# A change to a kernel

A Trainium2 kernel in raw Bass for eight cores. Each change is traced through the code before it is run; then its result is given, and at the end why.

## The inputs

From the reference program:

~~~python
kernel_name = 'mk_seq_postln_d1_jaxref_1024_49daa0'
def setup_inputs(seed: int = 0):
    np.random.seed(seed)
    _w = jnp.asarray
    def _L0_attn_setup():
        import jax, jax.numpy as jnp
        import numpy as np
        HEADS = 16
        EPS = 1e-06
        key = jax.random.key(seed)
        k0, k1, k2, k3, k4 = jax.random.split(key, 5)
        b, t, dim = (2, 2048, 1024)
        scale = 0.02
        return {'hidden_states': jax.random.normal(k0, (b, t, dim), dtype=jnp.float32), 'Wq': jax.random.normal(k1, (dim, dim), dtype=jnp.float32) * scale, 'Wk': jax.random.normal(k2, (dim, dim), dtype=jnp.float32) * scale, 'Wv': jax.random.normal(k3, (dim, dim), dtype=jnp.float32) * scale, 'Wo': jax.random.normal(k4, (dim, dim), dtype=jnp.float32) * scale}
    _L0_attn_in = _L0_attn_setup()
    def _L0_ffn_setup():
        import jax, jax.numpy as jnp
        import numpy as np
        B, S, IN, OUT = (4, 8192, 1024, 1024)
        EPS = 1e-06
        def _xla_quantized_matmul(x2d, weight_q, weight_scale):
            amax = jnp.max(jnp.abs(x2d), axis=-1, keepdims=True)
            x_scale = jnp.maximum(amax, EPS) / 127.0
            x_q = jnp.clip(jnp.round(x2d / x_scale), -128, 127).astype(jnp.int8)
            acc = jax.lax.dot_general(x_q, weight_q, (((1,), (1,)), ((), ())), preferred_element_type=jnp.int32)
            return acc.astype(jnp.float32) * x_scale * weight_scale[None, :]
        key = jax.random.key(seed)
        k1, k2, k3, k4 = jax.random.split(key, 4)
        x = jax.random.normal(k1, (B, S, IN), dtype=jnp.float32)
        weight_q = jax.random.randint(k2, (OUT, IN), -128, 128, dtype=jnp.int32).astype(jnp.int8)
        weight_scale = jax.random.uniform(k3, (OUT,), dtype=jnp.float32, minval=0.001, maxval=0.01)
        bias = jax.random.normal(k4, (OUT,), dtype=jnp.float32) * 0.01
        return {'x': x, 'weight_q': weight_q, 'weight_scale': weight_scale, 'bias': bias}
    _L0_ffn_in = _L0_ffn_setup()
    _d = {
        "L0_attn_hidden_states": _L0_attn_in["hidden_states"],
        "L0_attn_Wq": _L0_attn_in["Wq"],
        "L0_attn_Wk": _L0_attn_in["Wk"],
        "L0_attn_Wv": _L0_attn_in["Wv"],
        "L0_attn_Wo": _L0_attn_in["Wo"],
        "L0_ffn_weight_q": _L0_ffn_in["weight_q"],
        "L0_ffn_weight_scale": _L0_ffn_in["weight_scale"],
        "L0_ffn_bias": _L0_ffn_in["bias"],
    }
    _x0 = _d["L0_attn_hidden_states"]
    _d["L0_attn_hidden_states"] = jax.random.normal(jax.random.fold_in(jax.random.key(seed), 1), (8, 2048, 1024), dtype=_x0.dtype)
    del _x0
    return _d
~~~

## The kernel

This version passes the check below. Parts that the changes do not touch are left out, as marked.

~~~python
import contextlib
import numpy as np
import concourse.bass as bass
import concourse.mybir as mybir
from concourse.bass_utils import run_bass_kernel_spmd
F32 = mybir.dt.float32
F16 = mybir.dt.float16
I8 = mybir.dt.int8
AF = mybir.ActivationFunctionType
ALU = mybir.AluOpType
AX = mybir.AxisListType
NCORES = 8
T = 2048
D = 1024
H = 16
NT = T // 128
NCH = D // 128
NP = H // 2
QC = T // 512
GROUPS = ((0, 0, 512), (1, 0, 512), (2, 0, 512), (3, 0, 256), (3, 256, 256))
def group_of(t):
    return t // 4 if t < 12 else 3 + (t - 12) // 2
RSQRT2 = 0.7071067811865476
QSCALE = 0.125
EPS_Z = 1e-6
EPS_LN = 1e-5
HMAGIC = 1536.0
INV1024 = 1.0 / 1024.0
INV127 = 1.0 / 127.0
NU = 4
LOOK = 3
NB = 6
STEP_US = 0.86
SLOT_US = 0.215
QRING = 8
NX1 = 4
WRING = 7
VB = 130
VROW = NP * VB
SUM_DOWN = 2.0 ** -11
class Sem:
    def __init__(self, handle, name):
        self.h = handle
        self.n = 0
        self.name = name
class Prog:
    ENGINES = ("sync", "gpsimd", "tensor", "scalar", "vector")
    def __init__(self, nc, stack):
        self.nc = nc
        self.stack = stack
        self.q = {e: [] for e in self.ENGINES}
        self.passed = {}
        self.done = {e: self.sem("done_" + e) for e in ("gpsimd", "tensor", "scalar", "vector")}
    def sem(self, name):
        return Sem(self.stack.enter_context(self.nc.semaphore(name)), name)
    def _queue(self, eng, fn, waits, sem, k):
        todo = []
        for tok in waits:
            if tok is None:
                continue
            s, v = tok
            key = (eng, s.name)
            if v <= 0 or self.passed.get(key, 0) >= v:
                continue
            self.passed[key] = v
            todo.append((s, v))
        self.q[eng].append((todo, fn, sem, k))
    def op(self, eng, fn, waits=(), inc=True):
        s = self.done[eng]
        self._queue(eng, fn, waits, s if inc else None, 1)
        if inc:
            s.n += 1
        return (s, s.n)
    def dma(self, eng, fn, sem, waits=()):
        self._queue(eng, fn, waits, sem, 16)
        sem.n += 16
        return (sem, sem.n)
    def emit(self):
        def play(eng, todo):
            for waits, fn, sem, k in todo:
                for s, v in waits:
                    eng.wait_ge(s.h, v)
                inst = fn(eng)
                if sem is not None:
                    inst.then_inc(sem.h, k)
# ... lines 86 to 91 left out
def build_nc():
    nc = bass.Bass("TRN2", target_bir_lowering=False,
                   dynamic_dma_scratch_size=4096)
    d_xtok = nc.dram_tensor("x_tok", [T, D], F32, kind="ExternalInput").ap()
    d_xT = nc.dram_tensor("xT", [QC, 128, NCH * 512], F32, kind="ExternalInput").ap()
    d_wq = nc.dram_tensor("wq", [NP, 128, D], F32, kind="ExternalInput").ap()
    d_wk = nc.dram_tensor("wk", [NP, 128, D], F32, kind="ExternalInput").ap()
    d_wv = nc.dram_tensor("wv", [2, 128, NCH * 512], F32, kind="ExternalInput").ap()
    d_wo = nc.dram_tensor("wo", [2, 128, NCH * 512], F32, kind="ExternalInput").ap()
    d_wf = nc.dram_tensor("wf", [2, 128, NCH * 512], I8, kind="ExternalInput").ap()
    d_wsb = nc.dram_tensor("wsb", [128, D], F32, kind="ExternalInput").ap()
    d_biasb = nc.dram_tensor("biasb", [128, D], F32, kind="ExternalInput").ap()
    d_cst = nc.dram_tensor("cst", [128, 1216], F16, kind="ExternalInput").ap()
    d_out = nc.dram_tensor("out", [T, D], F32, kind="ExternalOutput").ap()
    d_z = nc.dram_tensor("zscr", [NB, 1024], F32, kind="Internal").ap()
    ctx = contextlib.ExitStack()
    P = Prog(nc, ctx)
    place = [4224]
    def sb(name, cols, dt, at=None, parts=128):
        size = cols * {F32: 4, F16: 2, I8: 1}[dt]
        if at is None:
            at = place[0]
            place[0] += (size + 31) // 32 * 32
        return nc.alloc_sbuf_tensor_at(name, [parts, cols], dt, offset=at)
# ... lines 116 to 129 left out
    osb = [sb(f"osb{i}", 1024, F32) for i in range(2)] + x1
# ... lines 131 to 135 left out
    biasb = sb("biasb_sb", D, F32)
    bs = [sb(f"bs{i}", VROW, F16) for i in range(2)]
    cst = sb("cst_sb", 1216, F16)
    consts = sb("consts", 8, F32)
    zg = [sb(f"zg{i}", 16, F32, parts=64) for i in range(NB)]
    ones = sb("ones", 128, F16)
    bsz = sb("bsz", 128, F16)
# ... lines 143 to 145 left out
    sel, fold, step = cst[:, 384:576], cst[:, 576:704], cst[:, 704:1216]
# ... lines 147 to 151 left out
    def st(i):
        return lambda a, b: stat[:, i * NT + a: i * NT + b]
    (S1a, S1b, SQ, MX, MN, M1, V1, MSQ, XS, RQ, S2, MM2, D1, S2a, S2b, SQ2) = [
        st(i) for i in range(16)]
    ps = [ctx.enter_context(nc.psum_tensor(f"ps{i}", [128, 1024], F32)) for i in range(2)]
    oab = ctx.enter_context(nc.psum_tensor("oab", [128, 1024], F32))
    fb = [ctx.enter_context(nc.psum_tensor(f"fb{i}", [128, 512], F32)) for i in range(2)]
    sem_c = {}
    tok_c = {}
    def load_c(name, dst, src, waits=()):
        sem_c[name] = P.sem("c_" + name)
        tok_c[name] = P.dma("sync", lambda e: e.dma_start(dst[:, :], src), sem_c[name], waits)
    P.op("vector", lambda e: e.memset(consts[:, 0:1], RSQRT2), inc=False)
    P.op("vector", lambda e: e.memset(consts[:, 1:2], EPS_LN), inc=False)
    vx_ones = vx[:, :].rearrange("p (b g) -> p b g", g=VB)[:, :, 64:66]
    P.op("vector", lambda e: e.memset(ones[:, :], 1.0), inc=False)
    t_const = P.op("vector", lambda e: e.memset(vx_ones, 1.0))
    tok_x = {}
    def xs(c, fi, a=0, b=512):
        return slot[x_slot[c]][:, fi * 512 + a: fi * 512 + b]
    def load_x(c, i, waits=()):
        s = P.sem(f"x{c}_{i}")
        a, b = i * 1024, (i + 1) * 1024
        tok_x[(c, 2 * i)] = tok_x[(c, 2 * i + 1)] = P.dma("gpsimd", lambda e: e.dma_start(
            slot[x_slot[c]][:, a:b], d_xT[c, :, a:b]), s, waits)
    tok_w = {}
    def load_wqk(name, dst, src, j):
        s = P.sem(f"{name}{j}")
        tok_w[(0, name, j)] = tok_w[(1, name, j)] = P.dma("gpsimd", lambda e: e.dma_start(
            dst[:, j * D:(j + 1) * D], src[j]), s)
# ... lines 182 to 186 left out
    def here():
        return (P.done["tensor"], P.done["tensor"].n)
    def load_ring(waits=()):
# ... lines 190 to 192 left out
        before = None
# ... lines 194 to 201 left out
        tok_w[ring_order[i]] = P.dma("gpsimd", lambda e: e.dma_start(
            wr[:, k * D:(k + 1) * D], src), sem_ring[k], [before] + list(waits))
    def load_w2(name, dst, src, half, i, waits=()):
        s = P.sem(f"{name}{half}_{i}")
        a, b = i * 1024, (i + 1) * 1024
        o = half * NCH * 512
        tok_w[(name, half, 2 * i)] = tok_w[(name, half, 2 * i + 1)] = P.dma(
            "gpsimd", lambda e: e.dma_start(dst[:, o + a: o + b], src[half, :, a:b]), s, waits)
    load_wqk("wk", wk, d_wk, 0)
    for i in range(4):
# ... lines 212 to 214 left out
    bank = {"n": 0, "free": [None, None], "at": [fb[0][:, :], fb[1][:, :]]}
    def take():
        i = bank["n"] % len(bank["at"])
        bank["n"] += 1
        run_until(lambda: not callable(bank["free"][i]))
        return bank["at"][i], i, bank["free"][i]
    def mm8(out, pairs, waits, box, per=2):
        n = len(pairs)
        for i, (lhs, rhs, w) in enumerate(pairs):
            tok = P.op("tensor", lambda e, lhs=lhs, rhs=rhs, i=i: e.matmul(
                out, lhs, rhs, start=(i == 0), stop=(i == n - 1)),
                list(w) + (list(waits) if i == 0 else []), inc=(i == n - 1))
            if i == n - 1:
                box.append(tok)
            if i % per == per - 1:
                yield per
# ... lines 231 to 240 left out
        bk, bi, free = take()
# ... lines 242 to 265 left out
        bk, bi, free = take()
# ... lines 267 to 275 left out
        base = kt * VROW + half * 4 * VB
# ... lines 277 to 279 left out
        tok = P.op("vector", lambda e: e.tensor_copy(dst[:, :, 66:130], src[:, :, 1, :]))
        evac_v[(c, tt, half)] = tok
        bank["free"][bi] = tok
    t_bs = {}
    def block_sums(c, part):
        for a, b in [((0, 3 * VB), (3 * VB, 6 * VB), (6 * VB, 8 * VB))[part]]:
            bk, bi, free = take()
            waits = [free, tok_c["cst"], t_const] + [evac_v[(c, tt, half)] for tt in range(4)
                                                     for half in range(2)]
            for j in range(4):
                kt = 4 * c + j
                tok = P.op("tensor", lambda e, j=j, kt=kt, bk=bk, a=a, b=b: e.matmul(
                    bk[:, 0:b - a], sel[:, 63 - j:191 - j], vx[:, kt * VROW + a: kt * VROW + b],
                    start=(j == 0), stop=(j == 3 and c == 0)), waits, inc=(j == 3 and c == 0))
                waits = []
                if j % 2:
                    yield 2
            if c:
                tok = P.op("tensor", lambda e, bk=bk, a=a, b=b: e.matmul(
                    bk[:, 0:b - a], fold, bs[(c - 1) % 2][:, a:b], start=False, stop=True),
                    [t_bs[c - 1]])
            dst = bs[c % 2]
            t = P.op("vector", lambda e, bk=bk, a=a, b=b: e.tensor_copy(dst[:, a:b], bk[:, 0:b - a]),
                     [tok, t_oconst.get(c - 2)])
            t = P.op("vector", lambda e, bk=bk, a=a, b=b: e.tensor_tensor(
                dst[64:128, a:b], bk[64:128, 0:b - a], dst[64:128, a:b], ALU.subtract), [t])
            bank["free"][bi] = t
        if part == 2:
            t_bs[c] = t
    t_oconst = {}
    clock = {"now": 0.0, "n": 0}
    later = []
    def at(delay, fn):
        later.append((clock["now"] + delay, clock["n"], fn))
        clock["n"] += 1
        later.sort(key=lambda x: x[:2])
    def run_later():
        while later and later[0][0] <= clock["now"]:
            later.pop(0)[2]()
    def run_until(there):
        while not there():
            clock["now"] = max(clock["now"], later[0][0])
            later.pop(0)[2]()
    t_u = {}
    t_sq = {}
    t_o = {}
    t_s = {}
    t_oev = [None, None]
    t_buf = {}
    t_norm = {}
    t_last = {}
    sem_zg = [P.sem(f"zg{i}") for i in range(NB)]
    sem_zs = [P.sem(f"zs{i}") for i in range(NB)]
    sem_zb = [P.sem(f"zb{i}") for i in range(NB)]
    sem_mv = [P.sem(f"mv{i}") for i in range(NB)]
    t_ofree = {}
    def u_tiles(c, first, width):
        per = 512 // width
        whole = 4 * c + first // 128
        out = [([(kt + i, 0, width, i * width) for i in range(per)], 512, 0) for kt in range(0, whole, per)]
        if width == 512:
            out.append(([(whole, 0, 512, 0)], 512, 128))
            out.append(([(whole + 2, 256, 256, 0)], 256, 128))
            out.append(([(whole + 3, 384, 128, 0), (whole + 1, 128, 384, 128)], 512, 256))
        else:
            out.append(([(whole + 1, 128, 128, 0), (whole, 0, 256, 128)], 384, 256))
        return out
    gu = [0]
    def attention(grp):
        c, first, width = GROUPS[grp]
        seq = []
        for p in range(NP):
            tiles = u_tiles(c, first, width)
            for i, (subs, cols, diag) in enumerate(tiles):
                seq.append((p, i, len(tiles), subs, cols, diag, gu[0]))
                gu[0] += 1
        def scores(p, i, n, subs, cols, diag, g):
            pt = ps[g % 2]
            s = (c * NP + p) % QRING
            waits = [t_sq.get(g - 2), evac_q[(c, p)]]
            for k, (kt, qo, w, col) in enumerate(subs):
                waits.append(evac_k[(kt // 4, p)])
                for ab in range(2):
                    r = ab * 64
                    last = ab == 1 and k == len(subs) - 1
                    tok = P.op("tensor", lambda e, r=r, kt=kt, qo=qo, w=w, col=col, ab=ab: e.matmul(
                        pt[:, ab * 512 + col: ab * 512 + col + w],
                        kT[r:r + 64, p * T + kt * 128: p * T + (kt + 1) * 128],
                        qT[r:r + 64, s * 512 + first + qo: s * 512 + first + qo + w],
                        start=True, stop=True, tile_position=(r, 0)), waits, inc=last)
                    waits = []
            t_s[g] = tok
            if i == n - 1:
                t_slast[c * NP + p] = tok
            u = ub[g % NU]
            src = pt[:, :].rearrange("p (a w) -> p a w", a=2)[:, :, 0:cols]
            dst = u[:, :].rearrange("p (a w) -> p a w", a=2)[:, :, 0:cols]
            tok = P.op("scalar", lambda e: e.activation(dst, src, AF.Square, bias=c_rs, scale=RSQRT2),
                       [t_s[g], t_o.get(g - NU), t_const])
            t_sq[g] = tok
            if diag:
                ud = u[:, :].rearrange("p (a w) -> p a w", a=2)[:, :, 0:diag]
                def mask():
                    t_u[g] = P.op("vector", lambda e: e.scalar_tensor_tensor(
                        ud, ud, 0.5, tri2[:, None, 0:diag].broadcast_to([128, 2, diag]),
                        ALU.add, ALU.mult), [t_sq[g], tok_c["cst"]])
                at(1.0, mask)
            else:
                t_u[g] = tok
        def outputs(p, i, n, subs, cols, diag, g):
            u = ub[g % NU]
            run_until(lambda: g in t_u)
            waits = [t_u[g]]
            final = grp * NP + p == len(GROUPS) * NP - 1
            if i == 0:
                for ab in range(2):
                    base = p * VB + ab * 2
                    t_oconst[c] = P.op("tensor", lambda e, ab=ab, base=base: e.matmul(
                        oab[:, ab * 512: ab * 512 + width], bs[c % 2][:, base: base + 128], step[:, first:first + width],
                        start=True, stop=False), [t_oev[ab], t_bs[c], t_const])
            if final and i == 0:
                t = P.op("vector", lambda e: e.tensor_copy(
                    bsz[:, :], bs[c % 2][:, 64:65].broadcast_to([128, 128])), [t_bs[c]])
                for ab in range(2):
                    P.op("tensor", lambda e, ab=ab: e.matmul(
                        oab[:, ab * 512 + width: ab * 512 + 2 * width], bsz[:, :],
                        step[:, first:first + width], start=False, stop=False), [t], inc=False)
            for k, (kt, qo, w, col) in enumerate(subs):
                for ab in range(2):
                    base = kt * VROW + p * VB + ab * 2
                    last = ab == 1 and k == len(subs) - 1
                    tok = P.op("tensor", lambda e, base=base, qo=qo, w=w, col=col, ab=ab, k=k: e.matmul(
                        oab[:, ab * 512 + qo: ab * 512 + qo + w],
                        vx[:, base: base + 128],
                        u[:, ab * 512 + col: ab * 512 + col + w],
                        start=False, stop=(i == n - 1 and k == len(subs) - 1 and not final)),
                        waits + [evac_v[(kt // 4, kt % 4, p // 4)]], inc=last)
                    waits = []
                    if final:
                        tok = P.op("tensor", lambda e, qo=qo, w=w, col=col, ab=ab, k=k: e.matmul(
                            oab[:, ab * 512 + width + qo: ab * 512 + width + qo + w], ones[:, :],
                            u[:, ab * 512 + col: ab * 512 + col + w],
                            start=False, stop=(i == n - 1 and k == len(subs) - 1)), [], inc=last)
            t_o[g] = tok
            if i == n - 1:
                if final:
                    finish_last(grp * NP + p, p, tok)
                else:
                    finish(grp * NP + p, p, tok)
        def finish_last(k, p, tok):
            b = k % 2
            run_until(lambda: t_buf[b][0] in t_norm)
            w = [tok, t_norm[t_buf[b][0]]]
            for q0 in range(0, width, 128):
                zb = rzb[b][:, q0:q0 + 128]
                P.op("vector", lambda e, zb=zb, q0=q0: e.tensor_scalar(
                    zb[0:64, :], oab[0:64, width + q0: width + q0 + 128], EPS_Z, None, ALU.add),
                    w, inc=False)
                w = []
                t = P.op("vector", lambda e, zb=zb, q0=q0: e.tensor_scalar(
                    zb[64:128, :], oab[64:128, 512 + width + q0: 512 + width + q0 + 128],
                    EPS_Z, None, ALU.add))
                t = P.op("vector", lambda e, zb=zb: e.reciprocal(zb, zb), [t])
                so = slot[o_slot[c]][:, p * 512 + first + q0: p * 512 + first + q0 + 128]
                P.op("vector", lambda e, so=so, zb=zb, q0=q0: e.tensor_tensor(
                    so[0:64, :], oab[0:64, q0:q0 + 128], zb[0:64, :], ALU.mult), [t], inc=False)
                t_last[4 * c + (first + q0) // 128] = t_norm[k] = P.op(
                    "vector", lambda e, so=so, zb=zb, q0=q0: e.tensor_tensor(
                        so[64:128, :], oab[64:128, 512 + q0: 512 + q0 + 128], zb[64:128, :], ALU.mult))
            t_oev[0] = t_oev[1] = t_norm[k]
        def finish(k, p, tok):
            b = k % (NB if grp == 0 else 2)
            w32 = width // 32
            before = t_buf.get(b)
            if before:
                run_until(lambda: before[0] in t_norm)
                before = t_norm[before[0]]
            t_buf[b] = (k,)
            t_oev[0] = P.op("scalar", lambda e: e.copy(osb[b][:, 0:width], oab[:, 0:width]),
                            [tok, before])
            t_oev[1] = P.op("vector", lambda e: e.tensor_copy(
                osb[b][:, 512:512 + width], oab[:, 512:512 + width]),
                            [tok, before])
            P.dma("sync", lambda e: e.dma_start(zg[b][0:32, 0:w32], osb[b][64:65, 0:width]),
                  sem_zg[b], [t_oev[0], before])
            tz = P.dma("sync", lambda e: e.dma_start(
                zg[b][32:64, 0:w32], osb[b][62:63, 512:512 + width]),
                       sem_zg[b], [t_oev[1]])
            tm = P.dma("sync", lambda e: e.dma_start(
                osb[b][64:128, 0:width], osb[b][64:128, 512:512 + width]), sem_mv[b], [tz])
            def invert():
                t = P.op("vector", lambda e: e.tensor_scalar(
                    zg[b][:, 0:w32], zg[b][:, 0:w32], EPS_Z, None, ALU.add), [tz])
                t = P.op("vector", lambda e: e.reciprocal(zg[b][:, 0:w32], zg[b][:, 0:w32]), [t])
                ts = P.dma("sync", lambda e: e.dma_start(d_z[b, 0:2 * width], zg[b][:, 0:w32]), sem_zs[b],
                           [t, before])
                P.dma("sync", lambda e: e.dma_start(
                    rzb[b][0:64, 0:width], d_z[b, 0:width][None, :].broadcast_to([64, width])), sem_zb[b], [ts])
                tb = P.dma("sync", lambda e: e.dma_start(
                    rzb[b][64:128, 0:width], d_z[b, width:2 * width][None, :].broadcast_to([64, width])), sem_zb[b])
                def norm():
                    t_norm[k] = P.op("gpsimd", lambda e: e.tensor_tensor(
                        slot[o_slot[c]][:, p * 512 + first: p * 512 + first + width],
                        osb[b][:, 0:width], rzb[b][:, 0:width],
                        ALU.mult), [tb, tm, t_ofree[c]])
                at(7.0, norm)
            at(16.0 if grp == 0 else 10.0, invert)
        for j in range(len(seq) + LOOK):
            if j < len(seq):
                scores(*seq[j])
            if j >= LOOK:
                outputs(*seq[j - LOOK])
            yield 1
    sem_xl = [P.sem(f"xl{i}") for i in range(NX1 + 4)]
    sem_ou = [P.sem(f"ou{i}") for i in range(NX1 + 4)]
    def home(t):
        return (x1[t % NX1], t % NX1) if t < NT - 4 else (x1_last[t - NT + 4], NX1 + t - NT + 4)
    t_xl = {}
    t_out = {}
    t_x1 = {}
    t_sq1 = {}
    t_chain = {}
    t_xq = {}
    t_xqT = {}
    t_tr = {}
    t_r2 = {}
    t_ff = {}
    t_mm2 = {}
    t_odone = {}
    t_xb = {}
    t_junk = [None]
    quant = [0]
    def load_tile(t):
        buf, b = home(t)
        if t < NT - 4:
            waits = [t_out.get(t - NX1), t_norm[t + 2] if t < NX1 else None]
        else:
            waits = [t_vdone[0]]
        t_xl[t] = P.dma("gpsimd", lambda e: e.dma_start(
            buf[:, :], d_xtok[t * 128:(t + 1) * 128, :]), sem_xl[b], waits + [here()])
    def out_pairs(t, half, a, b):
        c, tt = t // 4, t % 4
        return [(slot[o_slot[c]][:, p * 512 + tt * 128: p * 512 + (tt + 1) * 128],
                 wo[:, (half * NCH + p) * 512:(half * NCH + p + 1) * 512],
                 [t_last[t] if p == NP - 1 and t in t_last else t_norm[group_of(t) * NP + p],
                  tok_w[("wo", half, p)]]) for p in range(a, b)]
    def out_proj(t):
        c, tt = t // 4, t % 4
        buf, _ = home(t)
        run_until(lambda: all(group_of(t) * NP + p in t_norm for p in range(NP)))
        for half in range(2):
            bk, bi, free = take()
            box = []
            yield from mm8(bk, out_pairs(t, half, 0, NP), [free], box)
            t_odone[c] = box[0]
            acc = (S1a if half == 0 else S1b)(t, t + 1)
            xh = buf[:, half * 512:(half + 1) * 512]
            tok = P.op("vector", lambda e, bk=bk, xh=xh, acc=acc: e.scalar_tensor_tensor(
                xh, bk, 1.0, xh, ALU.mult, ALU.add, accum_out=acc), [box[0], t_xl[t]])
            bank["free"][bi] = tok
        P.op("vector", lambda e: e.reduce_max(MX(t, t + 1), buf[:, :], AX.X), [tok], inc=False)
        t_chain[t] = P.op("vector", lambda e: e.tensor_reduce(
            MN(t, t + 1), buf[:, :], AX.X, ALU.min))
        def square():
            t_sq1[t] = P.op("scalar", lambda e: e.activation(
                junk[:, :], buf[:, :], AF.Square, accum_out=SQ(t, t + 1)), [tok, t_junk[0]])
            t_junk[0] = t_sq1[t]
            if t % 2:
                at(3.5, lambda: chain1(t - 1, 2))
        at(1.2, square)
    def chain1(t0, n):
        a, b = t0, t0 + n
        V = lambda fn, w: P.op("vector", fn, w)
# ... lines 553 to 561 left out
        def root():
            ts = P.op("scalar", lambda e: e.activation(
                V1(a, b), V1(a, b), AF.Sqrt, bias=c_eps), [tv])
            at(1.8, lambda: scales(ts, t))
        def scales(ts, t):
            t = V(lambda e: e.reciprocal(V1(a, b), V1(a, b)), [ts, t])
            t = V(lambda e: e.tensor_tensor(XS(a, b), MX(a, b), V1(a, b), ALU.mult), [t])
            t = V(lambda e: e.tensor_scalar(XS(a, b), XS(a, b), 1e-6, INV127, ALU.max, ALU.mult), [t])
            t = V(lambda e: e.reciprocal(RQ(a, b), XS(a, b)), [t])
            t = V(lambda e: e.tensor_tensor(S2(a, b), V1(a, b), RQ(a, b), ALU.mult), [t])
            t = V(lambda e: e.tensor_tensor(MM2(a, b), M1(a, b), S2(a, b), ALU.mult), [t])
            tm = V(lambda e: e.tensor_scalar(
                MM2(a, b), MM2(a, b), -1.0, HMAGIC, ALU.mult, ALU.add), [t])
            for k in range(a, b):
                t_mm2[k] = tm
            quantize()
        at(1.5, root)
    def quantize():
        while quant[0] in t_mm2 and (quant[0] < 2 or quant[0] - 2 in t_tr):
            k = quant[0]
            quant[0] += 1
            buf, _ = home(k)
            t_xq[k] = P.op("vector", lambda e, k=k, buf=buf: e.tensor_scalar(
                xq[k % 2][:, :], buf[:, :], S2(k, k + 1), MM2(k, k + 1), ALU.mult, ALU.add),
                [t_mm2[k], t_tr.get(k - 2)])
    def turn(t):
        buf, _ = home(t)
        run_until(lambda: t in t_xq)
        bk, bi, free = take()
        pt = bk.bitcast(F16)
        waits = [free, t_xq[t], tok_c["cst"]]
        for j in range(NCH):
            tok = P.op("tensor", lambda e, j=j: e.transpose(
                pt[:, j * 128:(j + 1) * 128], xq[t % 2][:, j * 128:(j + 1) * 128], ident),
                waits, inc=(j == NCH - 1))
            waits = []
            if j % 4 == 3:
# ... lines 599 to 601 left out
        before = t_ff.get(t - 2)
        def back():
            t_xqT[t] = P.op("scalar", lambda e: e.activation(xqT[t % 2][:, :], pt, AF.Copy, bias=-HMAGIC),
                            [tok, before])
            bank["free"][bi] = t_xqT[t]
        bank["free"][bi] = back
        at(0.5, back)
        t_xb[t] = P.op("vector", lambda e: e.scalar_tensor_tensor(
            buf[:, :], buf[:, :], V1(t, t + 1), biasb[:, :], ALU.mult, ALU.add),
            [t_xq[t], tok_c["biasb"]])
    def ffn(t):
        buf, _ = home(t)
        run_until(lambda: t in t_xqT)
        te = t_xqT[t]
# ... lines 616 to 634 left out
        def square():
            t_sq1[(t, 2)] = P.op("scalar", lambda e: e.activation(
                junk[:, :], buf[:, :], AF.Square, accum_out=SQ2(t, t + 1)), [tok, t_junk[0]])
            t_junk[0] = t_sq1[(t, 2)]
            if t % 2:
                at(2.5, lambda: chain2(t - 1, 2))
        at(1.8, square)
    def chain2(t0, n):
        a, b = t0, t0 + n
        V = lambda fn, w: P.op("vector", fn, w)
# ... lines 645 to 650 left out
        def root():
            ts = P.op("scalar", lambda e: e.activation(
                D1(a, b), D1(a, b), AF.Sqrt, bias=c_eps), [tv])
            at(1.0, lambda: final(ts))
        def final(ts):
            t = V(lambda e: e.reciprocal(D1(a, b), D1(a, b)), [ts])
            for k in range(a, b):
                buf, bf = home(k)
                tf = P.op("vector", lambda e, k=k, buf=buf: e.tensor_scalar(
                    buf[:, :], buf[:, :], M1(k, k + 1), D1(k, k + 1), ALU.subtract, ALU.mult), [t])
                t_out[k] = P.dma("sync", lambda e, k=k, buf=buf: e.dma_start(
                    d_out[k * 128:(k + 1) * 128, :], buf[:, :]), sem_ou[bf], [tf])
        at(0.9, root)
    def post(it):
        kind, t = it[0], int(it[1:])
        if kind == "a":
            yield from out_proj(t)
        elif kind == "t":
            yield from turn(t)
        elif kind == "f":
            yield from ffn(t)
    def proj(c, items):
        for it in items:
            kind, i = it[0], int(it[1])
            if kind == "K":
                yield from proj_qk(c, i, "wk")
            elif kind == "Q":
                yield from proj_qk(c, i, "wq")
            elif kind == "V":
                yield from proj_v(c, i % 4, i // 4)
            elif kind == "S":
                yield from block_sums(c, i)
    def phase(c, order):
        for it in order.split():
# ... lines 685 to 688 left out
            elif it[0] == "W":
                load_w2("wf", wf, d_wf, int(it[1]), int(it[2]), [ring_used[(1, "wq", NP - 1)], here()])
            elif it == "C0":
                load_c("wsb", wsb, d_wsb, [here()])
            elif it == "C1":
                load_c("biasb", biasb, d_biasb, [here()])
            elif it[0] == "R":
                load_ring([here()])
            elif it[0] == "T":
                load_tile(int(it[1:]))
            elif it[0].isupper():
                yield from proj(min(c + 1, QC - 1), [it])
            else:
                yield from post(it)
    def drive(main, steps, fill, total):
        given = 0.0
        live = True
        for i, _ in enumerate(main):
            clock["now"] += STEP_US
            run_later()
            while live and given < total * (i + 1) / steps:
                w = next(fill, None)
                if w is None:
                    live = False
                elif w == 0:
                    given += 0.01
                    break
                else:
                    given += w
                    clock["now"] += SLOT_US * w
                    run_later()
        drain_fill(fill)
    def drain_fill(fill):
        for w in fill:
            clock["now"] += SLOT_US * w
            run_later()
    load_c("cst", cst, d_cst, [tok_w[(0, "wk", 3)]])
    for half in range(2):
        for i in range(4):
            load_w2("wv", wv, d_wv, half, i)
    for j in range(NP):
        load_wqk("wq", wq, d_wq, j)
    for i in range(4):
        load_x(1, i)
    drain_fill(proj(0, "K0 K1 K2 K3 K4 K5 K6 K7 V0 V1 V2 V3 V4 V5 V6 V7 Q0 S0 "
                       "Q1 S1 Q2 S2 Q3 Q4 Q5 Q6 Q7".split()))
    orders = [
        "K0 X20 K1 K2 X21 K3 K4 X22 K5 K6 X23 K7 V0 V1 O00 V2 O01 V3 O02 V4 O03 V5 O10 V6 O11 V7 C0 Q0 O12 S0 "
        "Q1 O13 S1 Q2 S2 Q3 R0 Q4 R0 Q5 C1 R0 Q6 R0 Q7",
        "K0 T0 K1 T1 K2 T2 K3 T3 K4 K5 W00 K6 a0 R0 W01 K7 W02 a1 V0 W03 a2 W10 V1 W11 a3 t0 W12 V2 t1 W13 f0 V3 X30 "
        "t2 f1 X31 V4 t3 f2 X32 V5 f3 X33 V6 V7 Q0 S0 Q1 S1 Q2 S2 Q3 Q4 Q5 Q6 Q7",
        "K0 T4 K1 T5 K2 T6 K3 T7 K4 K5 a4 K6 a5 K7 a6 V0 a7 t4 V1 t5 f4 V2 t6 f5 V3 t7 f6 V4 f7 V5 V6 V7 Q0 S0 "
        "Q1 S1 Q2 S2 Q3",
        "T8 T9 Q4 Q5 T10 T11 Q6 a8 a9 Q7 a10 t8 a11 t9 f8 T12 f9 T13 T14 T15",
        "t10 t11 f10 f11 a12 a13 t12 t13 f12 f13",
    ]
    cost = {"K": 8, "Q": 8, "V": 8, "S": 4, "a": 16, "t": 2, "f": 16}
    t_ofree[0] = t_xdone[0]
    for grp, (c, first, width) in enumerate(GROUPS):
        if first == 0 and c:
            t_ofree[c] = t_xdone[c] if c < QC - 1 else t_odone[1]
        total = sum(cost.get(it[0], 0) for it in orders[grp].split())
        steps = NP * len(u_tiles(c, first, width)) + LOOK
        drive(attention(grp), steps if grp < len(GROUPS) - 1 else steps - 8, phase(c, orders[grp]), total)
    bank["at"] = [x[:, a:a + 512] for x in (ps[0], ps[1], oab) for a in (0, 512)] + bank["at"]
    n = gu[0]
    bank["free"] = [t_sq[n - 1 if (n - 1) % 2 == 0 else n - 2]] * 2 + \
        [t_sq[n - 1 if (n - 1) % 2 else n - 2]] * 2 + [t_oev[0], t_oev[1]] + bank["free"]
    bank["n"] = 0
    run_until(lambda: not later)
    V = lambda fn, w=(): P.op("vector", fn, w)
    A = lambda fn, w=(): P.op("scalar", fn, w)
    c1 = lambda f, t: f(t, t + 1)
    cut = NP - 2
    part = {}
    def project(t, a, b):
        for half in range(2):
            if a == 0:
                part[(t, half)] = take()
            bk, bi, free = part[(t, half)]
            for i, (lhs, rhs, w) in enumerate(out_pairs(t, half, a, b)):
                tok = P.op("tensor", lambda e, bk=bk, lhs=lhs, rhs=rhs, i=i: e.matmul(
                    bk, lhs, rhs, start=(a + i == 0), stop=(a + i == NP - 1)),
                    w + ([free] if a + i == 0 else []), inc=(a + i == NP - 1))
            if b == NP:
                part[(t, half)] = (bk, tok)
    def hold(n):
        bk, bi, free = take()
        for i in range(n):
            tok = P.op("tensor", lambda e, bk=bk: e.matmul(
                bk, ident, step, start=True, stop=True), [free] if i == 0 else [], inc=(i == n - 1))
        bank["free"][bi] = tok
    def sums(t):
        buf, _ = home(t)
        for half in range(2):
            bk, tok = part[(t, half)]
            xh = buf[:, half * 512:(half + 1) * 512]
            tx = V(lambda e, bk=bk, xh=xh, acc=c1(S1a if half == 0 else S1b, t): e.scalar_tensor_tensor(
                xh, bk, 1.0, xh, ALU.mult, ALU.add, accum_out=acc), [tok, t_xl[t]])
        t_junk[0] = t_sq1[t] = A(lambda e: e.activation(
            junk[:, :], buf[:, :], AF.Square, scale=1.0 / 32.0, accum_out=c1(SQ, t)), [tx, t_junk[0]])
        return tx
    def scales(t, tx):
        buf, _ = home(t)
        m, v, d, mx, mn = c1(M1, t), c1(V1, t), c1(D1, t), c1(MX, t), c1(MN, t)
        xs_, rq, s2, mm2 = c1(XS, t), c1(RQ, t), c1(S2, t), c1(MM2, t)
        V(lambda e: e.reduce_max(mx, buf[:, :], AX.X), [tx])
        tm = V(lambda e: e.tensor_scalar(m, c1(S1a, t), c1(S1b, t), -INV1024, ALU.add, ALU.mult), [tx])
        tv = V(lambda e: e.scalar_tensor_tensor(v, m, m, c1(SQ, t), ALU.mult, ALU.subtract),
               [tm, t_sq1[t]])
        tv = A(lambda e: e.activation(v, v, AF.Sqrt, bias=c_eps, scale=-1.0), [tv])
        tn = V(lambda e: e.tensor_reduce(mn, buf[:, :], AX.X, ALU.min))
        tn = V(lambda e: e.tensor_scalar(mn, mn, m, -1.0, ALU.add, ALU.mult), [tn])
        td = V(lambda e: e.scalar_tensor_tensor(d, mx, m, mn, ALU.add, ALU.max), [tn])
        tv = V(lambda e: e.reciprocal(v, v), [tv])
        tx = V(lambda e: e.tensor_scalar(xs_, d, v, 1e-6, ALU.mult, ALU.max), [td, tv])
        tx = V(lambda e: e.tensor_scalar(xs_, xs_, INV127, None, ALU.mult), [tx])
        tx = V(lambda e: e.reciprocal(rq, xs_), [tx])
        tx = V(lambda e: e.tensor_tensor(s2, v, rq, ALU.mult), [tx])
        tx = V(lambda e: e.tensor_scalar(mm2, m, s2, HMAGIC, ALU.mult, ALU.add), [tx])
        t_xq[t] = A(lambda e: e.activation(
            xq[t % 2][:, :], buf[:, :], AF.Identity, bias=mm2, scale=s2), [tx, t_tr.get(t - 2)])
    def turned(t):
        bk, bi, free = take()
        pt = bk.bitcast(F16)
        for j in range(NCH):
            tok = P.op("tensor", lambda e, j=j: e.transpose(
                pt[:, j * 128:(j + 1) * 128], xq[t % 2][:, j * 128:(j + 1) * 128], ident),
                [free, t_xq[t]] if j == 0 else [], inc=(j == NCH - 1))
        t_xqT[t] = A(lambda e: e.activation(xqT[t % 2][:, :], pt, AF.Copy, bias=-HMAGIC),
                     [tok, t_ff.get(t - 2)])
        bank["free"][bi] = t_xqT[t]
    def biased(t):
        buf, _ = home(t)
        if t == ta:
            tg = P.op("gpsimd", lambda e: e.tensor_scalar(
                buf[:, :], buf[:, :], c1(V1, t), None, ALU.mult), [t_xq[t]])
            t_xb[t] = P.op("gpsimd", lambda e: e.tensor_tensor(
                buf[:, :], buf[:, :], biasb[:, :], ALU.add), [tg, tok_c["biasb"]])
        else:
            t_xb[t] = V(lambda e: e.scalar_tensor_tensor(
                buf[:, :], buf[:, :], c1(V1, t), biasb[:, :], ALU.mult, ALU.add), [t_xq[t], tok_c["biasb"]])
    def forward(t):
        for half in range(2):
            bk, bi, free = take()
            for fi in range(NCH):
                tok = P.op("tensor", lambda e, bk=bk, fi=fi, half=half: e.matmul(
                    bk, xqT[t % 2][:, fi * 128:(fi + 1) * 128],
                    wf[:, (half * NCH + fi) * 512:(half * NCH + fi + 1) * 512],
                    start=(fi == 0), stop=(fi == NCH - 1)),
                    [free, t_xqT[t], tok_w[("wf", half, fi)]], inc=(fi == NCH - 1))
            part[(t, 2 + half)] = (bk, tok)
    def added(t, half):
        buf, _ = home(t)
        bk, tok = part[(t, 2 + half)]
        xh = buf[:, half * 512:(half + 1) * 512]
        t1 = V(lambda e: e.scalar_tensor_tensor(
            bk, bk, c1(XS, t), wsb[:, half * 512:(half + 1) * 512], ALU.mult, ALU.mult),
            [tok, tok_c["wsb"]])
        tx = V(lambda e: e.scalar_tensor_tensor(
            xh, bk, 1.0, xh, ALU.mult, ALU.add, accum_out=c1(S2a if half == 0 else S2b, t)),
            [t1, t_xb[t]])
        t_r2[t] = tx
        t_junk[0] = t_sq1[(t, 2 + half)] = A(lambda e: e.activation(
            junk[:, 0:512], xh, AF.Square, scale=1.0 / 32.0, accum_out=c1(SQ2 if half == 0 else SQ, t)),
            [tx, t_junk[0]])
    def spread(t):
        m, v, q = c1(M1, t), c1(D1, t), c1(MSQ, t)
        tm = V(lambda e: e.tensor_scalar(m, c1(S2a, t), c1(S2b, t), -INV1024, ALU.add, ALU.mult), [t_r2[t]])
        tq = V(lambda e: e.tensor_tensor(q, c1(SQ2, t), c1(SQ, t), ALU.add), [t_sq1[(t, 3)]])
        tv = V(lambda e: e.scalar_tensor_tensor(v, m, m, q, ALU.mult, ALU.subtract), [tm, tq])
        return A(lambda e: e.activation(v, v, AF.Sqrt, bias=c_eps, scale=-1.0), [tv])
    def last_norm(t, tv):
        buf, bf = home(t)
        m, v, q = c1(M1, t), c1(D1, t), c1(MSQ, t)
        tv = V(lambda e: e.reciprocal(v, v), [tv])
        tb = V(lambda e: e.tensor_tensor(q, m, v, ALU.mult), [tv])
# ... lines 866 to 873 left out
    ta, tb = NT - 2, NT - 1
# ... lines 875 to 898 left out
_NC_CACHE = None
def kernel(L0_attn_hidden_states, L0_attn_Wq, L0_attn_Wk, L0_attn_Wv,
# ... lines 901 to 904 left out
    def by_pairs(w):
        w = np.asarray(w, np.float32).T.reshape(NCH, 128, NP, 128)
        return np.ascontiguousarray(w.transpose(2, 1, 0, 3)).reshape(NP, 128, D)
    def by_halves(w, dt):
        w = np.asarray(w, dt).T.reshape(NCH, 128, 2, 512)
        return np.ascontiguousarray(w.transpose(2, 1, 0, 3)).reshape(2, 128, NCH * 512)
    wsb = np.ascontiguousarray(np.broadcast_to(
        np.asarray(L0_ffn_weight_scale, np.float32)[None, :], (128, D)))
    biasb = np.ascontiguousarray(np.broadcast_to(
        np.asarray(L0_ffn_bias, np.float32)[None, :], (128, D)))
# ... lines 915 to 921 left out
    step = np.zeros((128, 512), np.float16)
# ... lines 923 to 929 left out
    if _NC_CACHE is None:
        _NC_CACHE = build_nc()
# ... lines 932 to 950 left out
~~~

## The check

Each version is built for the chip and then run in the instruction-level simulator with its race detector on. The run must end, and the outputs must be finite and agree with the reference within bounds. A version can fail by a data race, a semaphore race, a deadlock, NaN or inf, wrong values, a read of memory that it has not written, or a refusal by the build. The simulator fills memory that was never written with NaN and refuses most reads of bytes that still belong to an earlier tile.

## Change 1, to the kernel above

~~~diff
--- before.py
+++ after.py
@@ -29,6 +29,7 @@
 INV127 = 1.0 / 127.0
 NU = 4
 LOOK = 3
+END_FILL = 4
 NB = 6
 STEP_US = 0.86
 SLOT_US = 0.215
@@ -328,6 +329,7 @@
     t_buf = {}
     t_norm = {}
     t_last = {}
+    zbank = []
     sem_zg = [P.sem(f"zg{i}") for i in range(NB)]
     sem_zs = [P.sem(f"zs{i}") for i in range(NB)]
     sem_zb = [P.sem(f"zb{i}") for i in range(NB)]
@@ -348,6 +350,10 @@
     def attention(grp):
         c, first, width = GROUPS[grp]
         seq = []
+        def place_of(p):
+            if width == 512:
+                return 0, 512, (0, 1)
+            return 512 * (p % 2), 512 * (p % 2) + 256, (p % 2,)
         for p in range(NP):
             tiles = u_tiles(c, first, width)
             for i, (subs, cols, diag) in enumerate(tiles):
@@ -390,36 +396,41 @@
             u = ub[g % NU]
             run_until(lambda: g in t_u)
             waits = [t_u[g]]
+            at_ab = place_of(p)
+            banks = at_ab[2]
             final = grp * NP + p == len(GROUPS) * NP - 1
             if i == 0:
                 for ab in range(2):
                     base = p * VB + ab * 2
                     t_oconst[c] = P.op("tensor", lambda e, ab=ab, base=base: e.matmul(
-                        oab[:, ab * 512: ab * 512 + width], bs[c % 2][:, base: base + 128], step[:, first:first + width],
-                        start=True, stop=False), [t_oev[ab], t_bs[c], t_const])
+                        oab[:, at_ab[ab]: at_ab[ab] + width], bs[c % 2][:, base: base + 128],
+                        step[:, first:first + width], start=(ab == 0 or width == 512), stop=False),
+                        [t_oev[at_ab[ab] // 512], t_bs[c], t_const])
             if final and i == 0:
                 t = P.op("vector", lambda e: e.tensor_copy(
                     bsz[:, :], bs[c % 2][:, 64:65].broadcast_to([128, 128])), [t_bs[c]])
+                zbank.extend(take())
                 for ab in range(2):
                     P.op("tensor", lambda e, ab=ab: e.matmul(
-                        oab[:, ab * 512 + width: ab * 512 + 2 * width], bsz[:, :],
-                        step[:, first:first + width], start=False, stop=False), [t], inc=False)
+                        zbank[0][:, ab * 256: ab * 256 + width], bsz[:, :], step[:, first:first + width],
+                        start=(ab == 0), stop=False), [t, zbank[2]], inc=False)
             for k, (kt, qo, w, col) in enumerate(subs):
+                end = i == n - 1 and k == len(subs) - 1
                 for ab in range(2):
                     base = kt * VROW + p * VB + ab * 2
                     last = ab == 1 and k == len(subs) - 1
-                    tok = P.op("tensor", lambda e, base=base, qo=qo, w=w, col=col, ab=ab, k=k: e.matmul(
-                        oab[:, ab * 512 + qo: ab * 512 + qo + w],
+                    tok = P.op("tensor", lambda e, base=base, qo=qo, w=w, col=col, ab=ab, end=end: e.matmul(
+                        oab[:, at_ab[ab] + qo: at_ab[ab] + qo + w],
                         vx[:, base: base + 128],
                         u[:, ab * 512 + col: ab * 512 + col + w],
-                        start=False, stop=(i == n - 1 and k == len(subs) - 1 and not final)),
+                        start=False, stop=(end and (ab == 1 or width == 512))),
                         waits + [evac_v[(kt // 4, kt % 4, p // 4)]], inc=last)
                     waits = []
                     if final:
-                        tok = P.op("tensor", lambda e, qo=qo, w=w, col=col, ab=ab, k=k: e.matmul(
-                            oab[:, ab * 512 + width + qo: ab * 512 + width + qo + w], ones[:, :],
+                        tok = P.op("tensor", lambda e, qo=qo, w=w, col=col, ab=ab, end=end: e.matmul(
+                            zbank[0][:, ab * 256 + qo: ab * 256 + qo + w], ones[:, :],
                             u[:, ab * 512 + col: ab * 512 + col + w],
-                            start=False, stop=(i == n - 1 and k == len(subs) - 1)), [], inc=last)
+                            start=False, stop=(end and ab == 1)), [], inc=last)
             t_o[g] = tok
             if i == n - 1:
                 if final:
@@ -428,45 +439,52 @@
                     finish(grp * NP + p, p, tok)
         def finish_last(k, p, tok):
             b = k % 2
+            a0, b0, banks = place_of(p)
+            zs = zbank[0]
             run_until(lambda: t_buf[b][0] in t_norm)
             w = [tok, t_norm[t_buf[b][0]]]
             for q0 in range(0, width, 128):
                 zb = rzb[b][:, q0:q0 + 128]
                 P.op("vector", lambda e, zb=zb, q0=q0: e.tensor_scalar(
-                    zb[0:64, :], oab[0:64, width + q0: width + q0 + 128], EPS_Z, None, ALU.add),
-                    w, inc=False)
+                    zb[0:64, :], zs[0:64, q0: q0 + 128], EPS_Z, None, ALU.add), w, inc=False)
                 w = []
                 t = P.op("vector", lambda e, zb=zb, q0=q0: e.tensor_scalar(
-                    zb[64:128, :], oab[64:128, 512 + width + q0: 512 + width + q0 + 128],
-                    EPS_Z, None, ALU.add))
+                    zb[64:128, :], zs[64:128, 256 + q0: 256 + q0 + 128], EPS_Z, None, ALU.add))
                 t = P.op("vector", lambda e, zb=zb: e.reciprocal(zb, zb), [t])
                 so = slot[o_slot[c]][:, p * 512 + first + q0: p * 512 + first + q0 + 128]
                 P.op("vector", lambda e, so=so, zb=zb, q0=q0: e.tensor_tensor(
-                    so[0:64, :], oab[0:64, q0:q0 + 128], zb[0:64, :], ALU.mult), [t], inc=False)
+                    so[0:64, :], oab[0:64, a0 + q0: a0 + q0 + 128], zb[0:64, :], ALU.mult), [t], inc=False)
                 t_last[4 * c + (first + q0) // 128] = t_norm[k] = P.op(
                     "vector", lambda e, so=so, zb=zb, q0=q0: e.tensor_tensor(
-                        so[64:128, :], oab[64:128, 512 + q0: 512 + q0 + 128], zb[64:128, :], ALU.mult))
-            t_oev[0] = t_oev[1] = t_norm[k]
+                        so[64:128, :], oab[64:128, b0 + q0: b0 + q0 + 128], zb[64:128, :], ALU.mult))
+            for bank_no in banks:
+                t_oev[bank_no] = t_norm[k]
+            bank["free"][zbank[1]] = t_norm[k]
         def finish(k, p, tok):
             b = k % (NB if grp == 0 else 2)
             w32 = width // 32
+            chain = (16.0, 7.0) if grp == 0 else (10.0, 7.0) if grp == 1 else (6.0, 6.0)
+            if k == len(GROUPS) * NP - 2:
+                chain = (3.5, 4.0)
             before = t_buf.get(b)
             if before:
                 run_until(lambda: before[0] in t_norm)
                 before = t_norm[before[0]]
             t_buf[b] = (k,)
-            t_oev[0] = P.op("scalar", lambda e: e.copy(osb[b][:, 0:width], oab[:, 0:width]),
-                            [tok, before])
-            t_oev[1] = P.op("vector", lambda e: e.tensor_copy(
-                osb[b][:, 512:512 + width], oab[:, 512:512 + width]),
-                            [tok, before])
+            a0, b0, banks = place_of(p)
+            if width == 512:
+                ta = t_oev[0] = P.op("scalar", lambda e: e.copy(osb[b][:, 0:512], oab[:, 0:512]), [tok, before])
+                tb = t_oev[1] = P.op("vector", lambda e: e.tensor_copy(osb[b][:, 512:1024], oab[:, 512:1024]),
+                                     [tok, before])
+            else:
+                ta = tb = t_oev[banks[0]] = P.op("vector", lambda e: e.tensor_copy(
+                    osb[b][:, 0:512], oab[:, a0:a0 + 512]), [tok, before])
             P.dma("sync", lambda e: e.dma_start(zg[b][0:32, 0:w32], osb[b][64:65, 0:width]),
-                  sem_zg[b], [t_oev[0], before])
+                  sem_zg[b], [ta, before])
             tz = P.dma("sync", lambda e: e.dma_start(
-                zg[b][32:64, 0:w32], osb[b][62:63, 512:512 + width]),
-                       sem_zg[b], [t_oev[1]])
+                zg[b][32:64, 0:w32], osb[b][62:63, width:2 * width]), sem_zg[b], [tb])
             tm = P.dma("sync", lambda e: e.dma_start(
-                osb[b][64:128, 0:width], osb[b][64:128, 512:512 + width]), sem_mv[b], [tz])
+                osb[b][64:128, 0:width], osb[b][64:128, width:2 * width]), sem_mv[b], [tz])
             def invert():
                 t = P.op("vector", lambda e: e.tensor_scalar(
                     zg[b][:, 0:w32], zg[b][:, 0:w32], EPS_Z, None, ALU.add), [tz])
@@ -482,14 +500,14 @@
                         slot[o_slot[c]][:, p * 512 + first: p * 512 + first + width],
                         osb[b][:, 0:width], rzb[b][:, 0:width],
                         ALU.mult), [tb, tm, t_ofree[c]])
-                at(7.0, norm)
-            at(16.0 if grp == 0 else 10.0, invert)
+                at(chain[1], norm)
+            at(chain[0], invert)
         for j in range(len(seq) + LOOK):
             if j < len(seq):
                 scores(*seq[j])
             if j >= LOOK:
                 outputs(*seq[j - LOOK])
-            yield 1
+            yield END_FILL if width == 512 and j >= LOOK and seq[j - LOOK][1] == seq[j - LOOK][2] - 1 else 0
     sem_xl = [P.sem(f"xl{i}") for i in range(NX1 + 4)]
     sem_ou = [P.sem(f"ou{i}") for i in range(NX1 + 4)]
     def home(t):
@@ -512,6 +530,7 @@
     def load_tile(t):
         buf, b = home(t)
         if t < NT - 4:
+            run_until(lambda: t >= NX1 or t + 2 in t_norm)
             waits = [t_out.get(t - NX1), t_norm[t + 2] if t < NX1 else None]
         else:
             waits = [t_vdone[0]]
@@ -703,10 +722,10 @@
     def drive(main, steps, fill, total):
         given = 0.0
         live = True
-        for i, _ in enumerate(main):
+        for i, more in enumerate(main):
             clock["now"] += STEP_US
             run_later()
-            while live and given < total * (i + 1) / steps:
+            while live and given < total * (i + 1) / steps + more:
                 w = next(fill, None)
                 if w is None:
                     live = False
@@ -733,14 +752,14 @@
     drain_fill(proj(0, "K0 K1 K2 K3 K4 K5 K6 K7 V0 V1 V2 V3 V4 V5 V6 V7 Q0 S0 "
                        "Q1 S1 Q2 S2 Q3 Q4 Q5 Q6 Q7".split()))
     orders = [
-        "K0 X20 K1 K2 X21 K3 K4 X22 K5 K6 X23 K7 V0 V1 O00 V2 O01 V3 O02 V4 O03 V5 O10 V6 O11 V7 C0 Q0 O12 S0 "
-        "Q1 O13 S1 Q2 S2 Q3 R0 Q4 R0 Q5 C1 R0 Q6 R0 Q7",
-        "K0 T0 K1 T1 K2 T2 K3 T3 K4 K5 W00 K6 a0 R0 W01 K7 W02 a1 V0 W03 a2 W10 V1 W11 a3 t0 W12 V2 t1 W13 f0 V3 X30 "
+        "K0 X20 R0 K1 R0 K2 X21 R0 K3 R0 K4 X22 R0 K5 R0 K6 X23 R0 K7 V0 O00 V1 O01 V2 O02 V3 O03 V4 O10 V5 O11 "
+        "V6 O12 V7 O13 C0 Q0 S0 Q1 S1 Q2 S2 Q3 Q4 Q5 C1 Q6 Q7",
+        "K0 K1 T0 K2 T1 K3 T2 K4 T3 K5 W00 K6 a0 W01 K7 W02 a1 V0 W03 a2 W10 V1 W11 a3 t0 W12 V2 t1 W13 f0 V3 X30 "
         "t2 f1 X31 V4 t3 f2 X32 V5 f3 X33 V6 V7 Q0 S0 Q1 S1 Q2 S2 Q3 Q4 Q5 Q6 Q7",
         "K0 T4 K1 T5 K2 T6 K3 T7 K4 K5 a4 K6 a5 K7 a6 V0 a7 t4 V1 t5 f4 V2 t6 f5 V3 t7 f6 V4 f7 V5 V6 V7 Q0 S0 "
         "Q1 S1 Q2 S2 Q3",
         "T8 T9 Q4 Q5 T10 T11 Q6 a8 a9 Q7 a10 t8 a11 t9 f8 T12 f9 T13 T14 T15",
-        "t10 t11 f10 f11 a12 a13 t12 t13 f12 f13",
+        "t10 f10 t11 a12 a13 f11 t12 f12 t13 f13",
     ]
     cost = {"K": 8, "Q": 8, "V": 8, "S": 4, "a": 16, "t": 2, "f": 16}
     t_ofree[0] = t_xdone[0]
@@ -820,14 +839,8 @@
         bank["free"][bi] = t_xqT[t]
     def biased(t):
         buf, _ = home(t)
-        if t == ta:
-            tg = P.op("gpsimd", lambda e: e.tensor_scalar(
-                buf[:, :], buf[:, :], c1(V1, t), None, ALU.mult), [t_xq[t]])
-            t_xb[t] = P.op("gpsimd", lambda e: e.tensor_tensor(
-                buf[:, :], buf[:, :], biasb[:, :], ALU.add), [tg, tok_c["biasb"]])
-        else:
-            t_xb[t] = V(lambda e: e.scalar_tensor_tensor(
-                buf[:, :], buf[:, :], c1(V1, t), biasb[:, :], ALU.mult, ALU.add), [t_xq[t], tok_c["biasb"]])
+        t_xb[t] = V(lambda e: e.scalar_tensor_tensor(
+            buf[:, :], buf[:, :], c1(V1, t), biasb[:, :], ALU.mult, ALU.add), [t_xq[t], tok_c["biasb"]])
     def forward(t):
         for half in range(2):
             bk, bi, free = take()
~~~

### Trace

1. The hunks, in order.
 - `END_FILL = 4` and `zbank = []`: Python values only.
 - `place_of(p)`: for width 256, both heads of a pair go into `oab` bank p%2, at +0 and +256.
 - `outputs`: new addresses and start/stop flags; the last pair's Z sums move from `oab` to a bank of `fb` obtained by `take()`.
 - `finish_last`: reads `zs` and `a0`/`b0`; sets `t_oev[1]` and `bank["free"][zbank[1]]`.
 - `finish`: new delays; for width 256, one Vector copy of 512 columns; the DMAs use `width:2*width`.
 - `attention` yields 4 or 0; `drive` adds it to the fill target.
 - `load_tile` gains a `run_until`.
 - `orders`: strings 0, 1 and 4 are reordered. R0 goes from 4+1 to 7+0.
 - `biased`: the gpsimd branch for `ta` is removed.

2. Width 256, first trips. p=0 gives (0, 256, (0,)); p=1 gives (512, 768, (1,)); p=7 is like p=1. The opener of ab=0 has `start=True`, ab=1 has `start=False`. Is the ab=1 half overwritten or added to stale data? The Trainium skill's PSUM page says a first_mm matmul clears the bits of the whole 2 KiB bank over the quadrants it writes. `bs[..., base: base+128]` has 128 columns, so all four quadrants are cleared. The ab=1 opener follows on the PE, which starts and completes matmuls in order, finds clear bits on columns 256..511 and overwrites. All later matmuls have `start=False` and add. No second start falls in that bank before p+2. The values are right.

3. Bank reuse. The wait is `t_oev[at_ab[ab] // 512]`: 0//512 and 256//512 give 0; 512 and 768 give 1. Pair p+2 therefore waits on the copy of pair p. At group 2 to 3, p=0 waits on the Scalar copy of bank 0 and p=1 on the Vector copy of bank 1, each the only reader of its bank. While Vector copies bank 0, the PE fills bank 1. No same-bank access is left unordered.

4. `stop`: the ab=0 region never gets a stop at width 256. Nothing reads before `tok`, the ab=1 matmul that ends the pair, and the skill states that last_mm has no observable effect on hardware. The data is complete at `tok`.

5. `finish` at width 256. `osb[b][:, 0:512]` holds a at 0..255 and b at 256..511. The Z rows are `osb[64:65, 0:256]` and `osb[62:63, 256:512]`, matching `width:2*width`. The move into `osb[64:128, 0:256]` waits on `tz`, which is the count after both increments of `sem_zg[b]`, so both Z reads are over. The copy waits on `before`, the norm of the previous tenant, which itself waited on `tb` and `tm`. For k=24, b=0, `before` is the norm of k=22, written at width 512, and its move read 512..1023 before that norm ran. For width 512, the slices equal the old ones. `tb` inside `invert` is a local of that function; `ta` and `tb` in `finish` hide the outer names and are set on both branches.

6. The Z bank. Group 4: c=3, first=256, whole=14, so 7+1=8 tiles per pair, 67 steps; `outputs` for p=7, i=0 happens at j=59. `drive` gets 59 steps, so after i=58 the target is the whole total, 32+8+64=104. Could fill take the same `fb` bank after `zbank` is taken, with its old `free`? `take` alternates over two banks. The order ends in f13. If only the tail of f13 remains, its bank is the other one and no take follows. If f13 still had its second half, that take would again get the other bank. Two takes would be needed to reach the Z bank. A zero yield at i=58 could leave more work; turn and ffn are partly left out, so any zero yields in them cannot be counted. The printed totals leave no such work.

7. Z contents. Matmuls with `bsz` start with `start=(ab == 0)` and write columns 0..255 and 256..511 of the bank; they wait on `t` (bsz copy) and `zbank[2]`, which `run_until` has made non-callable. The `ones` matmuls add. The `finish_last` reads `zs[0:64, q0:...]` and `zs[64:128, 256+q0:...]` after `tok`, the last `ones` matmul. The normalised parts come from `oab[.., 512+q0]` and `oab[.., 768+q0]`, matching `place_of(7)`.

8. After the drive, `bank["free"]` takes `t_oev[0]` (Vector copy of p=6), `t_oev[1]` (`t_norm[39]`) and the two `fb` entries, the Z one being `t_norm[39]`. `finish_last` ran inside the drive, before the list was extended, so index `zbank[1]` meant the right bank.

9. `load_tile`: T0..T3 need `t_norm[2]`..`t_norm[5]`; `x1[t]` is `osb[t+2]`, used only by k=2..5. Group 0's `finish` calls all precede phase 1, so each pending norm is in `later` and `run_until` ends.

10. Delays and `END_FILL` change only the order in which work is queued. Could a `.get` now miss a token? `load_tile(8)` uses `t_out.get(4)`; f5 precedes T8 by t6..f7, V4..V7, Q0..Q3, far more than the roughly 6 us of chain2. T4..T7 stand likewise behind f0..f3 plus V6..Q7. All present. Group 3's Q7 completes at given about 64 of 132, by step 29 or so, while scores for p=7 begin at j=49. `evac_q` exists.

11. Order 4: "t10 f10 t11 a12 a13 f11 t12 f12 t13 f13". `back` for t12 needs `t_ff[10]`, queued; t13 needs `t_ff[11]`, queued. Quantising 12 and 13 needs `t_tr[10]` and `t_tr[11]`; t10 and t11 come first. a12 and a13 use their own `x1_last` buffers and stat columns, and `junk` is chained by `t_junk`. This closes.

12. R0 seven times, after K0..K6 of c=1. `load_ring` shows `[before] + list(waits)`, but how `before` and the slot's old content are found is left out, as is the memory of `wr`. Seven loads equal `WRING = 7`, and each also waits on `here()`, the PE count after the preceding K. Whether a slot's earlier tenant is freed by K or by something later cannot be decided from the printed lines. The O loads moved by one V have the same gap in phase. Queue waits name only tokens already issued, so no cycle arises.

13. `biased` on Vector for `ta`: `t_xq[t]` is Scalar's read of `buf`, so the overwrite is ordered; `added` waits on `t_xb`. V1 was read by waits behind the same chain. Vector operands are all SBUF and legal.

14. Weighing: no printed line yields a fault. The riskiest new access is the ab=1 opener with `start=False` in a shared bank, closed by `start=(ab == 0 or width == 512)` with the wait on `t_oev[at_ab[ab] // 512]`. The residue is the earlier ring loads, whose overlays are unseen. The forecast is that the version passes.

Verdict before the run: it passes the check (chance of passing: 80 in 100).

### Result

The version passed the check. It also gave the right result on a Trainium2 chip.

## Why change 1 passed

A near version failed with a data race:

~~~text
PsumBankConflict: PSUM bank conflict (core 0): Activation READ(oab) and the earlier PE WRITE(oab) both use PSUM bank 4, partitions 0-31, and nothing orders them: the earlier instruction is PE instruction #2032 and engine Activation is only synchronized with PE instructions through #2021.
Prior Instruction I-3398 :  PE Matmult out=[dt.float32@oab_set+256:[[1024, 128], [1, 256]]] in=[dt.float16@u3_66_set+256:[[1024, 128], [1, 256]], dt.float16@vx_44_set+1170:[[16640, 128], [1, 128]]] start_tensor_calc=False stop_tensor_calc=False tile_size=(128, 128) tile_position=(0, 0) 
[cut]
~~~

From that version to this one (the hunks that bear on the fault; 5 others are left out):

~~~diff
--- before.py
+++ after.py
@@ -326,8 +326,9 @@
     t_o = {}
     t_s = {}
-    t_oev = [[None, None], [None, None]]
+    t_oev = [None, None]
     t_buf = {}
     t_norm = {}
     t_last = {}
+    zbank = []
     sem_zg = [P.sem(f"zg{i}") for i in range(NB)]
     sem_zs = [P.sem(f"zs{i}") for i in range(NB)]
@@ -351,5 +352,7 @@
         seq = []
         def place_of(p):
-            return (0, (0, 1)) if width == 512 else (256 * (p % 2), (p % 2,))
+            if width == 512:
+                return 0, 512, (0, 1)
+            return 512 * (p % 2), 512 * (p % 2) + 256, (p % 2,)
         for p in range(NP):
             tiles = u_tiles(c, first, width)
@@ -392,8 +395,8 @@
         def outputs(p, i, n, subs, cols, diag, g):
             u = ub[g % NU]
-            off, halves = place_of(p)
-            zoff = 256 - off
             run_until(lambda: g in t_u)
             waits = [t_u[g]]
+            at_ab = place_of(p)
+            banks = at_ab[2]
             final = grp * NP + p == len(GROUPS) * NP - 1
             if i == 0:
@@ -401,29 +404,32 @@
                     base = p * VB + ab * 2
                     t_oconst[c] = P.op("tensor", lambda e, ab=ab, base=base: e.matmul(
-                        oab[:, ab * 512 + off: ab * 512 + off + width], bs[c % 2][:, base: base + 128], step[:, first:first + width],
-                        start=True, stop=False), [t_oev[ab][h] for h in halves] + [t_bs[c], t_const])
+                        oab[:, at_ab[ab]: at_ab[ab] + width], bs[c % 2][:, base: base + 128],
+                        step[:, first:first + width], start=(ab == 0 or width == 512), stop=False),
+                        [t_oev[at_ab[ab] // 512], t_bs[c], t_const])
             if final and i == 0:
                 t = P.op("vector", lambda e: e.tensor_copy(
                     bsz[:, :], bs[c % 2][:, 64:65].broadcast_to([128, 128])), [t_bs[c]])
+                zbank.extend(take())
                 for ab in range(2):
                     P.op("tensor", lambda e, ab=ab: e.matmul(
-                        oab[:, ab * 512 + zoff: ab * 512 + zoff + width], bsz[:, :],
-                        step[:, first:first + width], start=False, stop=False), [t, t_oev[ab][zoff // 256]], inc=False)
+                        zbank[0][:, ab * 256: ab * 256 + width], bsz[:, :], step[:, first:first + width],
+                        start=(ab == 0), stop=False), [t, zbank[2]], inc=False)
             for k, (kt, qo, w, col) in enumerate(subs):
+                end = i == n - 1 and k == len(subs) - 1
                 for ab in range(2):
                     base = kt * VROW + p * VB + ab * 2
                     last = ab == 1 and k == len(subs) - 1
-                    tok = P.op("tensor", lambda e, base=base, qo=qo, w=w, col=col, ab=ab, k=k: e.matmul(
-                        oab[:, ab * 512 + off + qo: ab * 512 + off + qo + w],
+                    tok = P.op("tensor", lambda e, base=base, qo=qo, w=w, col=col, ab=ab, end=end: e.matmul(
+                        oab[:, at_ab[ab] + qo: at_ab[ab] + qo + w],
                         vx[:, base: base + 128],
                         u[:, ab * 512 + col: ab * 512 + col + w],
-                        start=False, stop=(i == n - 1 and k == len(subs) - 1 and not final)),
+                        start=False, stop=(end and (ab == 1 or width == 512))),
                         waits + [evac_v[(kt // 4, kt % 4, p // 4)]], inc=last)
                     waits = []
                     if final:
-                        tok = P.op("tensor", lambda e, qo=qo, w=w, col=col, ab=ab, k=k: e.matmul(
-                            oab[:, ab * 512 + zoff + qo: ab * 512 + zoff + qo + w], ones[:, :],
+                        tok = P.op("tensor", lambda e, qo=qo, w=w, col=col, ab=ab, end=end: e.matmul(
+                            zbank[0][:, ab * 256 + qo: ab * 256 + qo + w], ones[:, :],
                             u[:, ab * 512 + col: ab * 512 + col + w],
-                            start=False, stop=(i == n - 1 and k == len(subs) - 1)), [], inc=last)
+                            start=False, stop=(end and ab == 1)), [], inc=last)
             t_o[g] = tok
             if i == n - 1:
@@ -467,21 +472,18 @@
                 before = t_norm[before[0]]
             t_buf[b] = (k,)
-            off, halves = place_of(p)
-            te = [None, None]
-            te[0] = P.op("scalar", lambda e: e.copy(osb[b][:, 0:width], oab[:, off:off + width]),
-                            [tok, before])
-            te[1] = P.op("vector", lambda e: e.tensor_copy(
-                osb[b][:, 512:512 + width], oab[:, 512 + off:512 + off + width]),
-                            [tok, before])
-            for ab in range(2):
-                for h in halves:
-                    t_oev[ab][h] = te[ab]
+            a0, b0, banks = place_of(p)
+            if width == 512:
+                ta = t_oev[0] = P.op("scalar", lambda e: e.copy(osb[b][:, 0:512], oab[:, 0:512]), [tok, before])
+                tb = t_oev[1] = P.op("vector", lambda e: e.tensor_copy(osb[b][:, 512:1024], oab[:, 512:1024]),
+                                     [tok, before])
+            else:
+                ta = tb = t_oev[banks[0]] = P.op("vector", lambda e: e.tensor_copy(
+                    osb[b][:, 0:512], oab[:, a0:a0 + 512]), [tok, before])
             P.dma("sync", lambda e: e.dma_start(zg[b][0:32, 0:w32], osb[b][64:65, 0:width]),
-                  sem_zg[b], [te[0], before])
+                  sem_zg[b], [ta, before])
             tz = P.dma("sync", lambda e: e.dma_start(
-                zg[b][32:64, 0:w32], osb[b][62:63, 512:512 + width]),
-                       sem_zg[b], [te[1]])
+                zg[b][32:64, 0:w32], osb[b][62:63, width:2 * width]), sem_zg[b], [tb])
             tm = P.dma("sync", lambda e: e.dma_start(
-                osb[b][64:128, 0:width], osb[b][64:128, 512:512 + width]), sem_mv[b], [tz])
+                osb[b][64:128, 0:width], osb[b][64:128, width:2 * width]), sem_mv[b], [tz])
             def invert():
                 t = P.op("vector", lambda e: e.tensor_scalar(
~~~

The likeliest break was a copy reading one half of a PSUM bank while the PE writes the other half. At width 256, `return 512 * (p % 2), 512 * (p % 2) + 256, (p % 2,)` puts both heads of a pair in one bank and the next pair in the other. The opener waits on `t_oev[at_ab[ab] // 512]`, so pair p+2 cannot enter until pair p's single copy ends.

The near version used `(256 * (p % 2), (p % 2,))`: both pairs shared each bank, and the wait `[t_oev[ab][h] for h in halves]` covered only the pair's own half. Its message shows a PE write at `oab_set+256`, width 256. The `vx` offset 1170 = 1040 + 130 gives kt 1, p 1, ab 0. The Activation read is likely pair 0's `e.copy` of bank 4; its instruction is cut. Its `tok` orders earlier PE work, not pair 1's.

The PSUM page states the rule: two engines must be ordered per bank and quadrant, even on disjoint columns. The same page's bit rule makes `start=(ab == 0 or width == 512)` right: one start clears the whole bank, and the second head overwrites clear bits.

The trace in hindsight. The forecast was right. Step 3 decided it, and step 2 closed the shared accumulation bank.

Step 10 is false in one detail: "f5 precedes T8 by t6..f7, V4..V7, Q0..Q3". The string reads `V2 t6 f5 V3 t7 f6 V4 f7`, so t6 stands before f5, and what follows f5 is V3, t7, f6, V4, f7, V5 to V7, then Q0 to Q3 with S0 to S2. The gap still exceeds chain2's 6.2 us of delays.

Step 12 is also inexact: "The O loads moved by one V" holds for O00 to O11, but O12 moved from after Q0 to after V6, and O13 from after Q1 to after V7. It left the ring and the `O` loads open because `load_ring` and parts of `phase` are left out; the pass settles that for the tested order. Step 6 left open whether the unseen lines of `turn` and `ffn` yield zero; the passing run raised no fault there.

To carry over. When a change lets two accumulation groups alternate inside PSUM, check that every copy-out is ordered against the next group's matmuls by bank and quadrant, not by column half. Where two groups open together in one bank and quadrant, check that no matmul after the first carries the start.
